# A change to a kernel

A Trainium2 kernel in raw Bass. Each change is traced through the code before it is run; then its result is given, and at the end why.

## The inputs

From the reference program:

~~~python
kernel_name = 'mk_adaln_d2_jaxref_r8_8f4403'
~~~

The reference program's inputs, by name, type and shape:

~~~text
L0_attn_x: float32 [2, 1024, 128]
L0_attn_w_qkv: float32 [384, 128]
L0_attn_w_proj: float32 [128, 128]
L0_attn_b_proj: float32 [128]
L0_attn_lambda_q1: float32 [4]
L0_attn_lambda_k1: float32 [4]
L0_attn_lambda_q2: float32 [4]
L0_attn_lambda_k2: float32 [4]
L0_attn_sub_norm_w: float32 [8]
L0_ffn_Wqkv: float32 [6, 128, 3072]
L0_ffn_q_scale: float32 [6, 64]
L0_ffn_k_scale: float32 [6, 64]
L0_ffn_Wo: float32 [6, 1024, 128]
L0_ffn_ln_g: float32 [6, 128]
L0_ffn_ln_b: float32 [6, 128]
L0_ffn_W1: float32 [6, 128, 682]
L0_ffn_b1: float32 [6, 682]
L0_ffn_W2: float32 [6, 341, 128]
L0_ffn_b2: float32 [6, 128]
L0_c: float32 [2, 128]
L0_wmod: float32 [128, 768]
L1_attn_Wq: float32 [128, 1024]
L1_attn_Wk: float32 [128, 1024]
L1_attn_Wv: float32 [128, 1024]
L1_attn_Wo: float32 [1024, 128]
L1_attn_bo: float32 [128]
L1_ffn_router_indices: int32 [256, 2]
L1_ffn_routing_weights: float32 [256, 8]
L1_ffn_gate_up_proj: float32 [8, 128, 256]
L1_ffn_gate_up_proj_bias: float32 [8, 256]
L1_ffn_down_proj: float32 [8, 128, 128]
L1_ffn_down_proj_bias: float32 [8, 128]
L1_c: float32 [2, 128]
L1_wmod: float32 [128, 768]
~~~

## The kernel

This version passes the check below. Parts that the changes do not touch are left out, as marked.

~~~python
from contextlib import ExitStack
import numpy as np
import concourse.bass as bass
from concourse import mybir
ALU = mybir.AluOpType
ACT = mybir.ActivationFunctionType
AX = mybir.AxisListType
F32 = mybir.dt.float32
BF16 = mybir.dt.bfloat16
I32 = mybir.dt.int32
ds = bass.ds
P = 128
D = 128
BATCHES, N = 2, 1024
TILES_PER_BATCH = N // P
# ... lines 16 to 18 left out
HEADS_B, DH, W = 16, 64, 32
# ... lines 20 to 25 left out
GROUPS = BATCHES * N // GROUP
HEADS_A, HD_A = 16, 4
VD_A = 2 * HD_A
MAPS = BATCHES * HEADS_A * 2
# ... lines 30 to 35 left out
TERMS = 6
TERMS_Q = ("hi", "hi", "mid", "mid", "hi", "lo")
TERMS_K = ("hi", "mid", "hi", "mid", "lo", "hi")
RING = 4
PAIRS_A = MAPS // 2
# ... lines 41 to 44 left out
ROUTED = 256
# ... lines 46 to 49 left out
    half = np.arange(0, DH, 2, dtype=np.float32)
# ... lines 51 to 66 left out
    before = np.where(k >= a, 0.0, -1e30)
# ... lines 68 to 74 left out
def layer_norm(nc, tag, res, src, dst, scale, shift, groups, width, eps, update=None, staggered=False):
    mean_mat, ident = res["mean_mat"], res["ident"]
    chunks = width // P
    with nc.cleanup_on_exit(), ExitStack() as ctx:
        def sb(name, shape, dt=F32):
            return ctx.enter_context(nc.sbuf_tensor(tag + name, shape, dt))
        def sem(name):
            return nc.alloc_semaphore(tag + name)
# ... lines 83 to 102 left out
        def _(pe):
# ... lines 104 to 108 left out
            for n in range(len(groups)):
# ... lines 110 to 118 left out
                for c in range(chunks):
                    last_mm = pe.matmul(ps_spread[n % 2][:, P * c:P * c + P], inv_sd[n % 2][:, c:c + 1].to_broadcast([P, P]), ident[:], start=True, stop=True)
                last_mm.then_inc(spread_ready, 1)
        @block.scalar
        def _(act):
# ... lines 124 to 131 left out
        def _(dve):
# ... lines 133 to 139 left out
            def centre(n):
# ... lines 141 to 144 left out
                dve.tensor_tensor(centred[n % 2][:], src[:, at:at + width], ps_mean[n % 2][:, 0:width], ALU.subtract).then_inc(centred_ready, 1)
# ... lines 146 to 165 left out
def load_and_modulate(nc, res, x_in, consts_in, c_in, wmod_in):
    x, ident, mod = res["x"], res["ident"], res["mod"]
    with nc.cleanup_on_exit(), ExitStack() as ctx:
        def sb(name, shape, dt=F32):
            return ctx.enter_context(nc.sbuf_tensor("p_" + name, shape, dt))
        def sem(name):
            return nc.alloc_semaphore("p_" + name)
# ... lines 173 to 195 left out
        def _(sp):
            sp.dma_start(ident[:], consts_in["ident"]).then_inc(ident_in, 16)
# ... lines 198 to 205 left out
        def _(pool):
# ... lines 207 to 215 left out
        def _(act):
# ... lines 217 to 223 left out
        def _(pe):
            pe.wait_ge(ident_in, 16)
            pe.wait_ge(x_loaded, 16)
            for n in range(GROUPS):
                if n >= 2:
                    pe.wait_ge(held, n - 1)
                for c in range(4):
                    last_mm = pe.transpose(ps_x[n % 2][:, P * c:P * c + P], tokens[:, 4 * n + c, :], ident[:])
# ... lines 232 to 238 left out
        def _(dve):
# ... lines 240 to 246 left out
            dve.tensor_copy(res["ident_b"][:], ident[:]).then_inc(steps, 1)
# ... lines 248 to 261 left out
def project_maps(nc, res, h, ins):
    ident = res["ident"]
    terms_q, terms_k, v_aug = res["terms_q"], res["terms_k"], res["v_aug"]
    with nc.cleanup_on_exit(), ExitStack() as ctx:
        def sb(name, shape, dt=F32):
            return ctx.enter_context(nc.sbuf_tensor("q_" + name, shape, dt))
        def sem(name):
            return nc.alloc_semaphore("q_" + name)
# ... lines 270 to 298 left out
        def _(sp):
# ... lines 300 to 306 left out
            for i, (to, names) in enumerate(((terms_q, TERMS_Q), (terms_k, TERMS_K))):
                rows = to.rearrange("(b m) (d t) n -> t b (m d) n", b=BATCHES, t=TERMS)
# ... lines 309 to 311 left out
                for t, name in enumerate(names):
                    for b in range(BATCHES):
                        sp.dma_start(rows[t, b], split[name][i][:, b * N:b * N + N]).then_inc(terms_out, 16)
            sp.wait_ge(terms_out, 16 * 2 * TERMS * BATCHES)
        @block.gpsimd
        def _(pool):
            pool.memset(v_aug[:], 1.0).then_inc(ones_set, 1)
        @block.tensor
        def _(pe):
            pe.wait_ge(loaded, 32)
            for i in range(4):
                last_mm = pe.transpose(ps_w[:, i, :], w_rows[:, i, :], ident[:])
# ... lines 324 to 340 left out
        def _(act):
            for G in range(2 * GROUPS):
# ... lines 343 to 345 left out
                act.activation(split["hi"][i][:, cols], ps_qk[G % 2][:], ACT.Copy).then_inc(hi_ready, 1)
                act.wait_ge(rest_ready, G + 1)
                act.activation(split["mid"][i][:, cols], rest[G % 2][:], ACT.Copy).then_inc(mid_ready, 1)
            act.wait_ge(ones_set, 1)
            for n in range(GROUPS):
                act.wait_ge(v_ready, n + 1)
                act.activation(v_aug[:, 4 * n:4 * n + 4, :, 0:VD_A], ps_v[n % 2][:].rearrange("p c (h e) -> p c h e", e=VD_A), ACT.Copy).then_inc(v_held, 1)
# ... lines 353 to 355 left out
        def _(dve):
            dve.wait_ge(w_turned, 1)
            dve.tensor_copy(w_t[:], ps_w[:, 0:3, :]).then_inc(w_held, 1)
            for G in range(2 * GROUPS):
# ... lines 360 to 364 left out
                dve.tensor_tensor(rest[G % 2][:], ps_qk[G % 2][:], split["hi"][i][:, cols], ALU.subtract).then_inc(rest_ready, 1)
                dve.wait_ge(mid_ready, G + 1)
                dve.tensor_tensor(split["lo"][i][:, cols], rest[G % 2][:], split["mid"][i][:, cols], ALU.subtract).then_inc(lo_ready, 1)
# ... lines 368 to 370 left out
            dve.tensor_reduce(lam_sums[:], lam_products[:], AX.X, ALU.add).then_inc(lam_steps, 1)
            dve.wait_ge(exps_ready, 1)
            dve.tensor_tensor(res["minus_lam"][:], lam_exps[:, 1:2], lam_exps[:, 0:1], ALU.subtract).then_inc(lam_steps, 1)
# ... lines 374 to 378 left out
def join_maps(nc, res):
    x, joined, head_mean, ident = res["x"], res["joined"], res["head_mean"], res["ident"]
    with nc.cleanup_on_exit(), ExitStack() as ctx:
        def sb(name, shape, dt=F32):
            return ctx.enter_context(nc.sbuf_tensor("j_" + name, shape, dt))
        def sem(name):
            return nc.alloc_semaphore("j_" + name)
# ... lines 386 to 423 left out
        def _(pool):
            pool.memset(eps[:], EPS_A * SHRINK * SHRINK).then_inc(eps_set, 1)
        @block.vector
        def _(dve):
# ... lines 428 to 457 left out
                dve.tensor_tensor(x[:, at:at + GROUP], x[:, at:at + GROUP], gated[n % 2][:], ALU.add).then_inc(x_ready, 1)
            invert(0)
            for n in range(GROUPS):
                join(n)
                if n + 1 < GROUPS:
                    invert(n + 1)
                keep(n)
                dve.wait_ge(kept_spread, n + 1)
                if n >= 2:
                    dve.wait_ge(y_ready, n - 1)
                dve.tensor_tensor(normed[n % 2][:], diff[n % 2][:], ps_kept[:], ALU.mult).then_inc(normed_ready, 1)
                if n >= 1:
                    update(n - 1)
            update(GROUPS - 1)
        @block.scalar
        def _(act):
            def widen(n):
                act.wait_ge(inv_ready, n + 1)
                if n >= 2:
                    act.wait_ge(inv_spread, n - 1)
                act.activation(inv_wide[n % 2][:].rearrange("p s c h e -> p (s c h) e"),
                               inv[n % 2][:].rearrange("p s c h -> p (s c h)").unsqueeze(2).to_broadcast([P, 2 * CH * HEADS_A, VD_A]), ACT.Copy).then_inc(inv_widened, 1)
            act.wait_ge(eps_set, 1)
            widen(0)
            for n in range(GROUPS):
                b = n // 2
                act.wait_ge(clipped_ready, n + 1)
                if n >= 2:
                    act.wait_ge(ms_ready, n - 1)
                act.activation(square[n % 2][:], clipped[n % 2][:], ACT.Square, scale=SHRINK).then_inc(square_ready, 1)
                if n + 1 < GROUPS:
                    widen(n + 1)
                act.wait_ge(ms_ready, n + 1)
                if n >= 2:
                    act.wait_ge(inv_rms_ready, n - 1)
                act.activation(rms[n % 2][:], ps_ms[:], ACT.Sqrt, bias=eps[:, 0:1]).then_inc(rms_ready, 1)
                act.wait_ge(y_ready, n + 1)
                if n >= 2:
                    act.wait_ge(x_ready, n - 1)
                act.activation(gated[n % 2][:], ps_y[:], ACT.Identity, scale=res["mod"][:, 0, 2, b:b + 1], bias=res["gated_bias"][:, b:b + 1]).then_inc(gated_ready, 1)
        @block.tensor
        def _(pe):
            head_column = head_mean[:, ::VD_A]
            def denominators_of(n):
                b, lo = n // 2, (n % 2) * GROUP
                if n >= 1:
                    pe.wait_ge(inv_ready, n)
                for side in range(2):
                    for c in range(CH):
                        last_mm = pe.matmul(ps_den[:, side, c, :], joined[b][:, 1, side, lo + P * c:lo + P * c + P], head_column, start=True, stop=True)
                last_mm.then_inc(den_turned, 1)
                pe.wait_ge(inv_widened, n + 1)
                if n >= 1:
                    pe.wait_ge(mean_ready, n)
                for side in range(2):
                    for c in range(CH):
                        last_mm = pe.matmul(ps_inv[:, side, P * c:P * c + P], inv_wide[n % 2][:, side, c].rearrange("p h e -> p (h e)"),
                                            ident[:], start=True, stop=True)
                last_mm.then_inc(inv_spread, 1)
            denominators_of(0)
            for n in range(GROUPS):
                if n + 1 < GROUPS:
                    denominators_of(n + 1)
                pe.wait_ge(square_ready, n + 1)
                if n >= 1:
                    pe.wait_ge(kept_ready, n)
                for c in range(CH):
                    last_mm = pe.matmul(ps_ms[:, c, :], square[n % 2][:, P * c:P * c + P], head_column, start=True, stop=True)
                last_mm.then_inc(ms_ready, 1)
                pe.wait_ge(kept_ready, n + 1)
                if n >= 1:
                    pe.wait_ge(normed_ready, n)
                for c in range(CH):
                    last_mm = pe.matmul(ps_kept[:, P * c:P * c + P], kept[n % 2][:, c].rearrange("p h e -> p (h e)"),
                                        ident[:], start=True, stop=True)
                last_mm.then_inc(kept_spread, 1)
                pe.wait_ge(normed_ready, n + 1)
                if n >= 1:
                    pe.wait_ge(gated_ready, n)
# ... lines 537 to 542 stand in the diff
        def pb(name, shape, dt=F32):
            return ctx.enter_context(nc.psum_tensor("a_" + name, shape, dt))
        def sem(name):
            return nc.alloc_semaphore("a_" + name)
# ... lines 547 to 582 stand in the diff
            def operands(p):
                slot = p % RING
                for side in range(2):
                    for copy in range(2):
                        lo = group(side, copy)
                        sp.dma_start(q_op[slot][lo:lo + ROWS, :], terms_q[2 * p + side]).then_inc(operands_in[slot], 16)
# ... lines 589 to 605 stand in the diff
                            lo = group(side, half) + VD_A * kind
                            sp.dma_start(joined[b][at:at + VD_A, kind, side, 512 * half:512 * half + 512],
                                         outT[p % 2][lo:lo + VD_A, :]).then_inc(out_sent[p % 2], 16)
            for p in range(RING - 1):
                sp.wait_ge(ones_set, p + 1)
                operands(p)
            rows(0)
            for p in range(PAIRS_A):
# ... lines 614 to 626 stand in the diff
        @block.gpsimd
# ... lines 628 to 654 stand in the diff
                p, qt, side = u // UNITS, u % UNITS // 2, u % 2
                slot = p % RING
                if u % UNITS == 0:
# ... lines 658 to 742 stand in the diff
    y, z, ident, ident_b, mean_mat = res["y"], res["z"], res["ident"], res["ident_b"], res["mean_mat"]
    rope_base, band, inner_tile = res["rope_base"], res["band"], res["inner_tile"]
    PAIRS = HEADS_B // 2
    with nc.cleanup_on_exit(), ExitStack() as ctx:
        def sb(name, shape, dt=F32):
            return ctx.enter_context(nc.sbuf_tensor("b_" + name, shape, dt))
        def pb(name, shape, dt=F32):
            return ctx.enter_context(nc.psum_tensor("b_" + name, shape, dt))
        def sem(name):
            return nc.alloc_semaphore("b_" + name)
        w_qkv = sb("w_qkv", [P, 2 * 3 * INNER])
        w_o = sb("w_o", [P, PAIRS, D])
        w_1 = sb("w_1", [P, 2 * MLP])
        w_2 = sb("w_2", [P, 3, D])
        bias_1 = sb("bias_1", [P, 6])
        vecs = sb("vecs", [P, 3])
        head_scale = sb("head_scale", [P, 4, DH])
        rope = sb("rope", [P, 2 * 4 * TILES_PER_BATCH, DH])
        xs = [sb(f"xs{i}", [P, P]) for i in range(2)]
        square_q = sb("square_q", [P, INNER])
        square_k = sb("square_k", [P, INNER])
        rot_q = sb("rot_q", [P, HEADS_B, DH])
        rot_k = sb("rot_k", [P, HEADS_B, DH])
        turned_q = sb("turned_q", [P, HEADS_B, DH])
        turned_k = sb("turned_k", [P, HEADS_B, DH])
        norm2 = sb("norm2", [P, 2 * HEADS_B])
        unused = sb("unused", [P, 1])
        norm = sb("norm", [P, 2 * HEADS_B])
        floored = sb("floored", [P, 2 * HEADS_B])
        inv_norm = sb("inv_norm", [P, 2 * HEADS_B])
        qT = sb("qT", [P, PAIRS, P])
        kT = [sb(f"kT{i}", [P, PAIRS, 2, W + P]) for i in range(2)]
        v = [sb(f"v{i}", [P, INNER]) for i in range(2)]
        v_edge = [sb(f"v_edge{i}", [P, INNER]) for i in range(2)]
        probs = sb("probs", [P, HEADS_B, 2, W])
        row_max = sb("row_max", [P, HEADS_B])
        row_sum = sb("row_sum", [P, HEADS_B])
        inv_sum = sb("inv_sum", [P, HEADS_B])
        packed = sb("packed", [P, HEADS_B, W])
        probsT = sb("probsT", [P, HEADS_B, P])
        edgeT = sb("edgeT", [P, HEADS_B, W])
        ones = sb("ones", [P, HEADS_B])
        outT = sb("outT", [P, PAIRS, P])
        centred = sb("centred", [P, GROUP])
        square_z = sb("square_z", [P, GROUP])
        sd = sb("sd", [P, GROUP // P])
        inv_sd = sb("inv_sd", [P, GROUP // P])
        scaled = sb("scaled", [P, GROUP])
        xn = sb("xn", [P, 2, GROUP])
        gelu = sb("gelu", [P, 3, GROUP])
        gated = sb("gated", [P, 3, GROUP])
        psQ = pb("psQ", [P, INNER])
        psK = pb("psK", [P, INNER])
        psS = pb("psS", [P, INNER])
        psD = [pb(f"psD{i}", [P, 512]) for i in range(2)]
        ps_gate = [psQ[:, 0:512], psQ[:, 512:1024], psK[:, 0:512]]
        ps_up = [psK[:, 512:1024], psS[:, 0:512], psS[:, 512:1024]]
        ps_norm = [psS[:, 512:1024], psD[1][:]]
        ps_y = [psD[0][:], psK[:, 0:512]]
        zeroed = sem("zeroed")
        w_qkv_in = sem("w_qkv_in")
        w_o_in = sem("w_o_in")
        scales_in = sem("scales_in")
        w_mlp_in = sem("w_mlp_in")
        rope_ready = sem("rope_ready")
        xs_ready = sem("xs_ready")
        q_ready = sem("q_ready")
        k_ready = sem("k_ready")
        v_half = sem("v_half")
        v_held = sem("v_held")
        v_edge_in = sem("v_edge_in")
        square_q_ready = sem("square_q_ready")
        square_k_ready = sem("square_k_ready")
        norm2_ready = sem("norm2_ready")
        norm_ready = sem("norm_ready")
        floored_ready = sem("floored_ready")
        inv_norm_ready = sem("inv_norm_ready")
        parts_q_ready = sem("parts_q_ready")
# ... lines 821 to 833 left out
        exp_ready = sem("exp_ready")
# ... lines 835 to 860 left out
        T8 = TILES_PER_BATCH
        LAST = DEPTH - 1
        TABLES = 4 * T8
        def tile_at(b, s, lag):
            return (b * T8 + s - lag) % TILES if isinstance(s, int) else b * T8 + s - lag
        def column(t):
            return t * P + t // T8 + 1
        def first_half(l, b):
            return isinstance(l, int) and l == 0 and b == 0
        def stream(eng, step, middle=None, mlp=None):
            def half(l, b, first=False):
                step(l, b, 0, 0, (0,) if first else (0, 1, 2))
                at = l * TILES + b * T8
                if first:
# ... lines 875 to 879 left out
                if mlp and not first:
                    mlp(l - 1 + b, 1 - b, at + 2, at)
                with eng.Fori(1, T8 // 2) as turn:
# ... lines 883 to 897 left out
        def _(sp):
            def load_qkv(l, slot):
                at = slot * 3 * INNER
# ... lines 901 to 921 left out
            def step(l, b, s, par, lags, ahead=None):
                if 0 in lags:
                    T = l * TILES + b * T8 + s
# ... lines 925 to 946 left out
        def _(pool):
# ... lines 948 to 956 left out
            for b in range(BATCHES):
                pool.memset(y[64:P, column(b * T8):column(b * T8) + 1], 0.0).then_inc(zeroed, 1)
# ... lines 959 to 961 left out
            def tables(l):
                pool.wait_ge(scales_in, 16 * 6 * (l + 1))
                for i in range(4):
                    pool.tensor_tensor(rope[:, ds(l % 2 * TABLES + i * T8, T8), :], rope_base[:, i],
                                       head_scale[:, i:i + 1, :].to_broadcast([P, T8, DH]), ALU.mult).then_inc(rope_ready, 1)
# ... lines 967 to 969 left out
            def step(l, b, s, par, lags, ahead=None):
                T = l * TILES + b * T8 + s
# ... lines 972 to 980 left out
                if 2 in lags:
# ... lines 982 to 990 left out
                    for j in (2, 3):
                        rows = slice(W * j, W * j + W)
                        pool.tensor_tensor(probsT[W * j - W:W * j, :, rows], packed[rows], ones[rows].unsqueeze(2).to_broadcast([W, HEADS_B, W]),
                                           ALU.mult).then_inc(high_back_ready, 1)
                        pool.wait_ge(high_back_ready, 2 * (T - 2) + j - 1)
                if 0 in lags:
# ... lines 997 to 1000 left out
                    elif 2 in lags:
                        pool.wait_ge(y_ready, GROUPS * l + 2 * b - 2)
                    add(rot_q, turned_q, parts_q_ready, sum_q_ready)
                    tokens_of((b * T8 + s + 1) % TILES, 1 - par)
# ... lines 1005 to 1016 left out
        def _(act):
# ... lines 1018 to 1029 left out
            def step(l, b, s, par, lags, ahead=None):
                T = l * TILES + b * T8 + s
                if 1 in lags:
                    act.wait_ge(scores_ready, T - 1)
                    act.wait_ge(kT_held, 4 * (T - 1))
                    act.activation(kT[1 - par][:, :, :, 0:W].rearrange("p a s k -> p (a s) k"),
                                   kT[par][:, :, :, P:P + W].rearrange("p a s k -> p (a s) k"),
                                   ACT.Copy, scale=inner_tile[:, ds(tile_at(b, s, 1), 1)]).then_inc(kT_old, 1)
                    for half in range(2):
                        act.wait_ge(qT_half, 2 * (T - 1) + half + 1)
                        act.activation(qT[:, 4 * half:4 * half + 4, :].rearrange("p a b -> p (a b)"), psD[half][:], ACT.Copy).then_inc(qT_held, 1)
                if 2 in lags:
                    act.wait_ge(packed_ready, T - 1)
                    act.wait_ge(out_half, 2 * (T - 2))
                    act.activation(edgeT[P - W:P], packed[0:W], ACT.Copy).then_inc(low_back_ready, 1)
                    act.activation(probsT[0:W, :, W:2 * W], packed[W:2 * W], ACT.Copy).then_inc(low_back_ready, 1)
# ... lines 1046 to 1049 left out
                if 1 in lags:
                    for half in range(2):
                        act.wait_ge(kT_half, 2 * (T - 1) + half + 1)
                        for side in range(2):
                            rows = slice(64 * side, 64 * side + 64)
                            act.activation(kT[1 - par][rows, 4 * half:4 * half + 4, side, W:W + P],
                                           psD[half][rows, :].rearrange("p (a b) -> p a b", b=P), ACT.Copy).then_inc(kT_held, 1)
# ... lines 1057 to 1062 left out
                def out_copy(half):
                    act.wait_ge(wo_ready, T - 2)
                    act.wait_ge(out_half, 2 * (T - 2) + half + 1)
                    act.activation(outT[:, 4 * half:4 * half + 4, :].rearrange("p a b -> p (a b)"), psD[half][:], ACT.Copy).then_inc(outT_held, 1)
                if 1 in lags:
                    act.activation(unused[:], res["eps"][:, 0:1], ACT.Exp)
                if 2 in lags:
                    out_copy(0)
                if 1 in lags:
                    act.wait_ge(shifted_ready, T)
                    act.activation(probs[:], probs[:], ACT.Exp, scale=QK_SCALE).then_inc(exp_ready, 1)
                if 2 in lags:
                    out_copy(1)
# ... lines 1076 to 1078 left out
                if 0 in lags:
# ... lines 1080 to 1082 left out
                    for half in range(2):
                        act.wait_ge(v_half, 2 * T + half + 1)
                        act.activation(v[par][:, 512 * half:512 * half + 512], psD[half][:], ACT.Copy).then_inc(v_held, 1)
# ... lines 1086 to 1099 left out
        def _(pe):
# ... lines 1101 to 1112 left out
            def spread(l, b, n):
                pe.wait_ge(inv_sd_ready, l * GROUPS + 2 * b + n + 1)
                for c in range(GROUP // P):
                    last_mm = pe.matmul(ps_norm[n][:, P * c:P * c + P], inv_sd[:, c:c + 1].to_broadcast([P, P]), ident[:], start=True, stop=True)
                last_mm.then_inc(spread_ready, 1)
            def step(l, b, s, par, lags, ahead=None):
                T = l * TILES + b * T8 + s
# ... lines 1120 to 1122 left out
                def turn(src, unit, held, done):
                    pe.wait_ge(unit, T)
                    for half in range(2):
                        if held is not None:
                            pe.wait_ge(held, 2 * (T - 1) + half + 1)
                        for pair in range(4 * half, 4 * half + 4):
                            last_mm = pe.transpose(psD[half][:, P * (pair % 4):P * (pair % 4) + P],
                                                   src[:, 2 * pair:2 * pair + 2, :].rearrange("p a b -> p (a b)"), ident[:])
# ... lines 1131 to 1151 left out
                if 1 in lags:
                    if 2 in lags:
                        pe.wait_ge(z_ready, T - 2)
                    for half in range(2):
                        pe.matmul(psS[:, 512 * half:512 * half + 512].rearrange("p (a b) -> p a b", b=2 * W), ident_b[:],
# ... lines 1157 to 1168 left out
                if 2 in lags:
# ... lines 1170 to 1178 left out
                    for half in range(2):
                        for pair in range(4 * half, 4 * half + 4):
                            for side in range(2):
                                head = 2 * pair + side
                                rows = slice(64 * side, 64 * side + 64)
                                at = P * (pair % 4)
                                pe.matmul(psD[half][rows, at:at + P], v[par][:, DH * head:DH * head + DH], probsT[:, head, :],
                                          start=(pair % 4 == 0), stop=False, skip_group_check=True)
                        for pair in range(4 * half, 4 * half + 4):
                            for side in range(2):
                                head = 2 * pair + side
                                rows = slice(64 * side, 64 * side + 64)
                                at = P * (pair % 4)
                                last_mm = pe.matmul(psD[half][rows, at:at + W], v_edge[par][:, DH * head:DH * head + DH], edgeT[:, head, :],
                                                    start=False, stop=True, skip_group_check=True)
                        last_mm.then_inc(out_half, 1)
                if ahead:
# ... lines 1196 to 1198 left out
                    mean(ahead[0], ahead[1], 0, ahead[2] - T8 // 2)
                if 0 in lags:
                    for half in range(2):
                        if 2 in lags:
                            pe.wait_ge(outT_held, 2 * (T - 2) + half + 1)
                        elif 1 in lags:
# ... lines 1205 to 1209 left out
                if 2 in lags:
# ... lines 1211 to 1217 left out
                    for pair in range(PAIRS):
                        last_mm = pe.matmul(psS[:, 0:P], w_o[:, pair, :], outT[:, pair, :], start=(pair == 0), stop=(pair == PAIRS - 1))
# ... lines 1220 to 1256 left out
        def _(dve):
            dve.wait_ge(zeroed, 10)
            def centre(l, b, n):
# ... lines 1260 to 1264 left out
                dve.tensor_tensor(centred[:], z[:, at:at + GROUP], ps_norm[n], ALU.subtract).then_inc(centred_ready, 1)
# ... lines 1266 to 1275 left out
            def step(l, b, s, par, lags, ahead=None):
                T = l * TILES + b * T8 + s
                def rotary_cos(ps, rot, parts, halfT, tab):
                    dve.wait_ge(halfT, 2 * T)
                    dve.tensor_tensor(rot[:], ps[:].rearrange("p (h d) -> p h d", d=DH),
                                      rope[:, ds(l % 2 * TABLES + tab * T8 + s, 1), :].to_broadcast([P, HEADS_B, DH]), ALU.mult).then_inc(parts, 1)
                def rotary_sin(ps, turned, parts, tab):
                    swapped = ps[:].rearrange("p (h s d) -> p h s d", s=2, d=DH // 2)[:, :, ::-1, :]
                    table = rope[:, ds(l % 2 * TABLES + (tab + 1) * T8 + s, 1), :].to_broadcast([P, HEADS_B, DH]).rearrange("p h (s d) -> p h s d", s=2)
                    dve.tensor_tensor(turned[:].rearrange("p h (s d) -> p h s d", s=2), swapped, table, ALU.mult).then_inc(parts, 1)
                def squared_norm(squares, squared, lo):
                    dve.wait_ge(squared, T + 1)
                    dve.tensor_reduce(norm2[:, lo:lo + HEADS_B], squares[:].rearrange("p (h d) -> p h d", d=DH), AX.X, ALU.add).then_inc(norm2_ready, 1)
# ... lines 1289 to 1296 left out
                if 1 in lags:
                    dve.wait_ge(scores_ready, T)
                    scores = psS[:].rearrange("p (h k) -> p h k", k=2 * W)
                    dve.tensor_reduce(row_max[:], scores, AX.X, ALU.max).then_inc(max_ready, 1)
# ... lines 1301 to 1306 left out
                if 1 in lags:
# ... lines 1308 to 1310 left out
                    rows = probs[:].rearrange("p h c k -> p h (c k)")
                    dve.tensor_tensor(rows, scores, row_max[:].unsqueeze(2).to_broadcast([P, HEADS_B, 2 * W]), ALU.subtract).then_inc(shifted_ready, 1)
# ... lines 1313 to 1317 left out
                if 1 in lags:
                    dve.wait_ge(exp_ready, T)
                    dve.tensor_reduce(row_sum[:], rows, AX.X, ALU.add).then_inc(sum_ready, 1)
# ... lines 1321 to 1334 left out
                if 1 in lags:
# ... lines 1336 to 1341 left out
                    for j in range(P // W):
                        rows = slice(W * j, W * j + W)
                        dve.transpose(probsT[rows, :, rows], probs[rows, :, 1, :]).then_inc(probsT_ready, 1)
                        if j == 0 and ahead:
                            scale(ahead[0], ahead[1], 0)
                elif ahead:
# ... lines 1348 to 1372 left out
def linear_attention(nc, res, h, wts, before):
    x, ident, causal, mod = res["x"], res["ident"], res["causal"], res["mod"]
    PAIRS = HEADS_C // 2
    AUG = DH + 1
    with nc.cleanup_on_exit(), ExitStack() as ctx:
        def sb(name, shape, dt=F32):
            return ctx.enter_context(nc.sbuf_tensor("c_" + name, shape, dt))
        def pb(name, shape, dt=F32):
            return ctx.enter_context(nc.psum_tensor("c_" + name, shape, dt))
        def sem(name):
            return nc.alloc_semaphore("c_" + name)
# ... lines 1384 to 1402 left out
        with nc.Block() as loads:
            @loads.sync
            def _(sp):
# ... lines 1406 to 1412 left out
        ps_out = [pb(f"ps_out{i}", [P, 512]) for i in range(2)]
# ... lines 1414 to 1450 left out
        def _(pool):
# ... lines 1452 to 1463 left out
        def _(pe):
            def step(eng, turn, par, lags, steady):
                g = 2 * turn + par
                prev = 1 - par
                for j in range(4):
# ... lines 1469 to 1495 left out
                    if 1 in lags:
# ... lines 1497 to 1503 left out
                        for pair in (2 * j, 2 * j + 1):
                            lo = 2 * AUG * (pair % 2)
                            eng.matmul(ps_out[j % 2][:, lo:lo + 2 * AUG], qT[prev][:, pair, :],
                                       state[prev][:, pair].rearrange("p s e -> p (s e)"), start=True, stop=False, skip_group_check=True)
                            for side in range(2):
                                last_mm = eng.matmul(ps_out[j % 2][:, lo + AUG * side:lo + AUG * side + AUG], products[j % 2][:, 2 * (pair % 2) + side, :],
                                                     v[prev][:, 2 * pair + side, :], start=False, stop=True, skip_group_check=True)
                        last_mm.then_inc(out_ready, 1)
                    if 2 in lags:
# ... lines 1513 to 1515 left out
                        for i in range(2):
                            last_mm = eng.transpose(ps_turn[:, P * i:P * i + P],
                                                    attn[par][:, 4 * j + 2 * i:4 * j + 2 * i + 2, :].rearrange("p a b -> p (a b)"), ident[:])
                        last_mm.then_inc(turned, 1)
                if 1 in lags:
# ... lines 1521 to 1523 left out
                    for half in range(2):
                        eng.wait_ge(attn_ready, 4 * (g - 1) + 3 + half)
                        for head in range(8):
                            pair, side = divmod(head, 2)
                            lo = DH * (8 * half + head)
                            last_mm = eng.matmul(ps_out[half][DH * side:DH * side + DH, AUG * pair:AUG * pair + AUG],
# ... lines 1530 to 1540 left out
        def _(act):
            act.wait_ge(ones_set, 2)
            def step(eng, turn, par, lags, steady):
                g = 2 * turn + par
                for j in range(4):
                    if 0 in lags and j == 3:
                        if steady:
                            eng.wait_ge(state_ready, 2 * (g - 1))
                        for half in range(2):
                            eng.wait_ge(proj_ready, 8 * g + 7 + half)
                            eng.activation(v[par][:, 8 * half:8 * half + 8, 0:DH], ps_proj[half][:].rearrange("p (h e) -> p h e", e=DH), ACT.Copy).then_inc(v_held, 1)
                    if 2 in lags:
                        eng.wait_ge(turned, 4 * (g - 2) + j + 1)
                        eng.wait_ge(wo_ready, g - 2)
                        eng.activation(attnT[:, 2 * j:2 * j + 2, :].rearrange("p a b -> p (a b)"), ps_turn[:], ACT.Copy).then_inc(attnT_held, 1)
# ... lines 1556 to 1562 left out
        def _(dve):
# ... lines 1564 to 1566 left out
            def normalise(eng, T, j, par):
                eng.wait_ge(out_ready, 4 * T + j + 1)
                sums = ps_out[j % 2][:, 0:4 * AUG].rearrange("p (h e) -> p h e", e=AUG)
# ... lines 1570 to 1573 left out
            def step(eng, turn, par, lags, steady):
# ... lines 1575 to 1581 left out
                for j in range(4):
# ... lines 1583 to 1591 left out
                    if 0 in lags and j < 3:
# ... lines 1593 to 1598 left out
                        for half in range(2):
# ... lines 1600 to 1603 left out
                            elif j == 1:
                                for side in range(2):
                                    rows = slice(DH * side, DH * side + DH)
                                    eng.tensor_scalar(kT[par][rows, cols, side, :], ps_proj[half][rows, :].rearrange("p (a b) -> p a b", b=P),
# ... lines 1608 to 1610 left out
                if 1 in lags:
                    normalise(eng, T, 3, prev)
                    for half in range(2):
                        eng.wait_ge(state_ready, 2 * T + half + 1)
                        for side in range(2):
                            rows = slice(DH * side, DH * side + DH)
                            to = state[prev][rows, 4 * half:4 * half + 4, side, :]
                            eng.tensor_tensor(to, to, ps_out[half][rows, 0:4 * AUG].rearrange("p (a e) -> p a e", e=AUG), ALU.add).then_inc(state_added, 1)
            peeled(step)(dve)
def experts(nc, res, h, wts, before):
    x, ident = res["x"], res["ident"]
    PARTS = ROUTED // P
    tokens = slice(1, 1 + ROUTED)
    with nc.cleanup_on_exit(), ExitStack() as ctx:
        def sb(name, shape, dt=F32):
            return ctx.enter_context(nc.sbuf_tensor("d_" + name, shape, dt))
        def pb(name, shape, dt=F32):
            return ctx.enter_context(nc.psum_tensor("d_" + name, shape, dt))
        def sem(name):
            return nc.alloc_semaphore("d_" + name)
# ... lines 1631 to 1635 left out
        chosen_i = sb("chosen_i", [P, PARTS, TOP_K], I32)
        chosen = sb("chosen", [P, PARTS, TOP_K])
        router = sb("router", [P, PARTS, EXPERTS])
        numbers = sb("numbers", [P, EXPERTS])
        picked = sb("picked", [P, PARTS, TOP_K, EXPERTS])
        weight = sb("weight", [P, PARTS, EXPERTS])
# ... lines 1642 to 1650 left out
        with nc.Block() as loads:
            @loads.sync
            def _(sp):
# ... lines 1654 to 1663 left out
        ps_out = pb("ps_out", [P, ROUTED])
# ... lines 1665 to 1684 left out
        def _(pool):
# ... lines 1686 to 1695 left out
        def _(pe):
            pe.wait_ge(loaded, 64)
            for i in range(2):
                last_mm = pe.transpose(ps_small[:, EXPERTS * i:EXPERTS * i + EXPERTS], bias_rows[:, i::2], ident[0:EXPERTS, 0:EXPERTS])
            last_mm.then_inc(small_turned, 1)
            def expert_in(e):
# ... lines 1702 to 1708 left out
                if e == 0:
                    pe.wait_ge(router_steps, 2 * PARTS * TOP_K)
                for c in range(PARTS):
                    last_mm = pe.matmul(ps_weight[s][:, P * c:P * c + P], weight[:, c, e:e + 1].to_broadcast([P, P]), ident[:], start=True, stop=True)
# ... lines 1713 to 1716 left out
            for c in range(PARTS):
                last_mm = pe.transpose(ps_small[0:EXPERTS, P * c:P * c + P], weight[:, c, :], ident[:])
# ... lines 1719 to 1722 left out
            pe.matmul(ps_out[:], bias_out[:], weightT[:], start=True, stop=False)
            for e in range(EXPERTS):
                pe.wait_ge(inter_ready, e + 1)
                pe.matmul(ps_out[:], w_out[:, e, :], inter[e % 2][:], start=False, stop=(e == EXPERTS - 1)).then_inc(out_ready, 1)
# ... lines 1727 to 1729 left out
        def _(act):
# ... lines 1731 to 1736 left out
        def _(dve):
# ... lines 1738 to 1742 left out
            for k in range(TOP_K):
                for c in range(PARTS):
# ... lines 1745 to 1772 left out
            dve.scalar_tensor_tensor(out=x[:, tokens], in0=ps_out[:], scalar=res["mod"][:, 1, 5, 0:1], in1=x[:, tokens],
                                     op0=ALU.mult, op1=ALU.add).then_inc(x_ready, 1)
def store(nc, res, out):
    x, ident = res["x"], res["ident"]
    with nc.cleanup_on_exit(), ExitStack() as ctx:
        rows = [ctx.enter_context(nc.sbuf_tensor(f"o_rows{n}", [P, 4, D], F32)) for n in range(GROUPS)]
# ... lines 1779 to 1784 left out
        def _(pe):
            for n in range(GROUPS):
                for c in range(4):
                    at = group_column(n) + P * c
                    last_mm = pe.transpose(ps_rows[n][:, c, :], x[:, at:at + P], ident[:])
                last_mm.then_inc(turned, 1)
        @block.vector
        def _(dve):
            for n in range(GROUPS):
                dve.wait_ge(turned, n + 1)
                dve.tensor_copy(rows[n][:], ps_rows[n][:]).then_inc(held, 1)
        @block.sync
        def _(sp):
            for n in range(GROUPS):
                b, lo = n // 2, (n % 2) * GROUP
                sp.wait_ge(held, n + 1)
                sp.dma_start(out[b, lo:lo + GROUP, :].rearrange("(c p) d -> p c d", p=P), rows[n][:]).then_inc(sent, 16)
            sp.wait_ge(sent, 16 * GROUPS)
def build(nc, ins, consts, out):
    terms_q = nc.dram_tensor("terms_q", [MAPS, HD_A * TERMS, N], BF16).ap()
    terms_k = nc.dram_tensor("terms_k", [MAPS, HD_A * TERMS, N], BF16).ap()
    with ExitStack() as ctx:
        def sb(name, shape, dt=F32):
            return ctx.enter_context(nc.sbuf_tensor(name, shape, dt))
        res = {
            "x": sb("x", [P, STATE]), "y": sb("y", [P, STATE]), "z": sb("z", [P, STATE]),
            "mod": sb("mod", [P, 2, 6, BATCHES]),
            "ident": sb("ident", [P, P]), "ident_b": sb("ident_b", [P, P], BF16),
# ... lines 1813 to 1820 left out
        with ExitStack() as inner:
            def sb_a(name, shape, dt=F32):
                return inner.enter_context(nc.sbuf_tensor(name, shape, dt))
# ... lines 1824 to 1848 left out
def shape_constants():
    same = np.kron(np.eye(HEADS_A), np.ones((VD_A, VD_A)))
    return {
        "ident": np.eye(P, dtype=np.float32),
# ... lines 1853 to 1872 left out
~~~

## The check

Each version is built for the chip and then run in the instruction-level simulator with its race detector on. The run must end, and the outputs must be finite and agree with the reference within bounds. A version can fail by a data race, a semaphore race, a deadlock, NaN or inf, wrong values, a read of memory that it has not written, or a refusal by the build. The simulator fills memory that was never written with NaN and refuses most reads of bytes that still belong to an earlier tile.

## Change 1, to the kernel above

~~~diff
--- before.py
+++ after.py
@@ -537,6 +537,7 @@
                 pe.matmul(ps_y[:], res["w_proj"][:], normed[n % 2][:], start=True, stop=True).then_inc(y_ready, 1)
 def attention_maps(nc, res):
     terms_q, terms_k, v_aug, joined, ident = res["terms_q"], res["terms_k"], res["v_aug"], res["joined"], res["ident"]
+    ident_b = res["ident_b"]
     with nc.cleanup_on_exit(), ExitStack() as ctx:
         def sb(name, shape, dt=F32):
             return ctx.enter_context(nc.sbuf_tensor("a_" + name, shape, dt))
@@ -547,36 +548,49 @@
         T8 = TILES_PER_BATCH
         ROWS = HD_A * TERMS
         UNITS = 2 * T8
-        LEAD = 6
+        LEAD = 9
         HALVES = 4 * T8
+        PARTS = 2 * T8
         SLOTS = 18
         EXPS = exp_of(HALVES * PAIRS_A - 1) + 1
+        WARM = 24
+        WARM_SLOTS = (8,)
         q_op = [sb(f"q_op{i}", [P, N], BF16) for i in range(RING)]
         k_op = [sb(f"k_op{i}", [P, N], BF16) for i in range(RING)]
         expT = sb("expT", [P, SLOTS * 512])
-        minus_max = [sb(f"minus_max{i}", [P, UNITS]) for i in range(2)]
-        max_hi = [sb(f"max_hi{i}", [UNITS, P], BF16) for i in range(2)]
-        max_lo = [sb(f"max_lo{i}", [UNITS, P], BF16) for i in range(2)]
+        minus_max = [sb(f"minus_max{i}", [P, 2, 2, T8]) for i in range(2)]
+        max_hi = [sb(f"max_hi{i}", [P, 2, T8], BF16) for i in range(2)]
+        max_rows = [sb(f"max_rows{i}", [4 * T8, P], BF16) for i in range(2)]
         outT = [sb(f"outT{i}", [P, 512]) for i in range(2)]
         ps_max = [pb(f"ps_max{i}", [P, N]) for i in range(2)]
         ps_scoresT = pb("ps_scoresT", [P, 3 * 512])
         ps_out = pb("ps_out", [P, 512])
-        ps_row = ps_max[1][0:UNITS, 0:P]
+        ps_row = ps_scoresT[0:4 * T8, 1024:1024 + P]
         ones_set = sem("ones_set")
         operands_in = [sem(f"operands_in{i}") for i in range(RING)]
         max_scores = sem("max_scores")
         max_taken = sem("max_taken")
-        row_turned = sem("row_turned")
         max_hi_ready = sem("max_hi_ready")
         max_lo_ready = sem("max_lo_ready")
+        row_turned = sem("row_turned")
+        row_held = sem("row_held")
         row_in = [sem(f"row_in{i}") for i in range(RING)]
         scoresT_ready = sem("scoresT_ready")
         exp_ready = sem("exp_ready")
-        pv_done = sem("pv_done")
+        part_weighed = sem("part_weighed")
         out_held = sem("out_held")
         out_sent = [sem(f"out_sent{i}") for i in range(2)]
         def group(side, copy):
             return 32 * (2 * side + copy)
+        def slot_of_unit(u):
+            i = u - UNITS - LEAD
+            return 4 * (i // 3) + 1 + i % 3
+        def slot_of_part(w):
+            return 4 * (w // 3) + 5 + w % 3
+        turn_at = {}
+        for p in range(1, PAIRS_A):
+            turn_at[(slot_of_unit(UNITS * p + UNITS - 1) + 4) // 2 * 2 + 1] = p
+        part_at = {slot_of_part(w): w for w in range(PARTS * PAIRS_A)}
         block = ctx.enter_context(nc.Block())
         @block.sync
         def _(sp):
@@ -589,17 +603,15 @@
                         sp.dma_start(k_op[slot][lo:lo + ROWS, :], terms_k[2 * p + side]).then_inc(operands_in[slot], 16)
             def rows(p):
                 slot = p % RING
-                sp.wait_ge(max_hi_ready, p + 1)
-                sp.wait_ge(max_lo_ready, p + 1)
+                sp.wait_ge(row_held, p + 1)
                 for side in range(2):
                     for copy in range(2):
                         lo = group(side, copy) + ROWS
-                        sp.dma_start(q_op[slot][lo:lo + 1, :], max_hi[p % 2][T8 * side:T8 * side + T8, :]).then_inc(row_in[slot], 16)
-                        sp.dma_start(q_op[slot][lo + 1:lo + 2, :], max_lo[p % 2][T8 * side:T8 * side + T8, :]).then_inc(row_in[slot], 16)
+                        sp.dma_start(q_op[slot][lo:lo + 2, :], max_rows[p % 2][2 * T8 * side:2 * T8 * side + 2 * T8, :]).then_inc(row_in[slot], 16)
             def store(p):
                 b, head = divmod(p, HEADS_A)
                 at = VD_A * head
-                sp.wait_ge(out_held, p + 1)
+                sp.wait_ge(out_held, 2 * p + 2)
                 for side in range(2):
                     for half in range(2):
                         for kind in range(2):
@@ -614,13 +626,13 @@
                 if p == 0:
                     sp.wait_ge(ones_set, RING)
                 else:
-                    sp.wait_ge(pv_done, T8 * p)
+                    sp.wait_ge(part_weighed, PARTS * p)
                 if p + RING - 1 < PAIRS_A:
                     operands(p + RING - 1)
+                if p + 1 < PAIRS_A:
+                    rows(p + 1)
                 if p >= 1:
                     store(p - 1)
-                if p + 1 < PAIRS_A:
-                    rows(p + 1)
             store(PAIRS_A - 1)
             for done in out_sent:
                 sp.wait_ge(done, 128 * PAIRS_A // 2)
@@ -628,27 +640,45 @@
         def _(pool):
             for t in k_op:
                 pool.memset(t[:], 1.0).then_inc(ones_set, 1)
+            for p in range(PAIRS_A):
+                pool.wait_ge(max_taken, UNITS * (p + 1))
+                if p >= 2:
+                    pool.wait_ge(max_lo_ready, p - 1)
+                pool.tensor_copy(max_hi[p % 2][:], minus_max[p % 2][:, :, 0, :]).then_inc(max_hi_ready, 1)
+                pool.wait_ge(max_hi_ready, p + 1)
+                pool.tensor_tensor(minus_max[p % 2][:, :, 1, :], minus_max[p % 2][:, :, 0, :], max_hi[p % 2][:], ALU.subtract).then_inc(max_lo_ready, 1)
         @block.scalar
         def _(act):
-            def out_copy(p):
-                act.wait_ge(pv_done, T8 * (p + 1))
+            def row_copy(p):
+                act.wait_ge(row_turned, p + 1)
                 if p >= 2:
+                    act.wait_ge(row_in[(p - 2) % RING], 64 * ((p - 2) // RING + 1))
+                act.activation(max_rows[p % 2][:], ps_row, ACT.Copy).then_inc(row_held, 1)
+            def out_copy(p, part):
+                act.wait_ge(part_weighed, PARTS * p + PARTS - 1 + part)
+                if p >= 2 and part == 0:
                     act.wait_ge(out_sent[p % 2], 128 * (p // 2))
-                act.activation(outT[p % 2][:], ps_out[:], ACT.Copy).then_inc(out_held, 1)
-            copied = 0
+                act.activation(outT[p % 2][:, 256 * part:256 * part + 256], ps_out[:, 256 * part:256 * part + 256], ACT.Copy).then_inc(out_held, 1)
+            def out_copy_of(w):
+                if w % PARTS >= PARTS - 2:
+                    out_copy(w // PARTS, w % PARTS - (PARTS - 2))
+            row_copy(0)
             for e in range(EXPS):
                 first = 3 * (e // 2) + 2 * (e % 2)
                 size = min(2 - e % 2, HALVES * PAIRS_A - first)
                 end = first + size
+                if e in turn_at:
+                    row_copy(turn_at[e])
                 act.wait_ge(scoresT_ready, end)
                 if end > SLOTS:
-                    act.wait_ge(pv_done, (end - 1 - SLOTS) // 4 + 1)
+                    act.wait_ge(part_weighed, 2 * ((end - 1 - SLOTS) // 4 + 1))
                 to, at = 512 * (first % SLOTS), 512 * (first % 3)
                 act.activation(expT[:, to:to + 512 * size], ps_scoresT[:, at:at + 512 * size], ACT.Exp, scale=SCALE_A).then_inc(exp_ready, 1)
-                if end >= HALVES * (copied + 1) + 8:
-                    out_copy(copied)
-                    copied += 1
-            out_copy(PAIRS_A - 1)
+                if e in part_at:
+                    out_copy_of(part_at[e])
+            for w in range(PARTS * PAIRS_A):
+                if slot_of_part(w) >= EXPS:
+                    out_copy_of(w)
         @block.tensor
         def _(pe):
             def max_scores_of(u):
@@ -658,85 +688,73 @@
                     pe.wait_ge(operands_in[slot], 128 * (p // RING + 1))
                 if u >= 2:
                     pe.wait_ge(max_taken, u - 1)
-                if u % UNITS == 1 and p >= 1:
-                    pe.wait_ge(max_lo_ready, p)
                 for half in range(2):
                     lo = group(side, half)
                     last_mm = pe.matmul(ps_max[u % 2][:, 512 * half:512 * half + 512], q_op[slot][lo:lo + ROWS, P * qt:P * qt + P],
                                         k_op[slot][lo:lo + ROWS, 512 * half:512 * half + 512], start=True, stop=True)
                 last_mm.then_inc(max_scores, 1)
-                if u % UNITS == 0 and p >= 1:
-                    turn_row(p - 1)
             def turn_row(p):
-                pe.wait_ge(max_taken, UNITS * (p + 1))
-                pe.transpose(ps_row, minus_max[p % 2][:], ident[:]).then_inc(row_turned, 1)
-            def scores(p, kt, side, place):
-                slot = p % RING
-                for half in range(2):
-                    n = HALVES * p + 4 * kt + place + half
+                pe.wait_ge(max_lo_ready, p + 1)
+                pe.transpose(ps_row, minus_max[p % 2][:].rearrange("p s k t -> p (s k t)"), ident[:]).then_inc(row_turned, 1)
+            def scores(e):
+                first = 3 * (e // 2) + 2 * (e % 2)
+                for n in range(first, min(first + 2 - e % 2, HALVES * PAIRS_A)):
+                    p, kt, side, half = n // HALVES, n % HALVES // 4, 1 - n % 4 // 2, n % 2
+                    slot = p % RING
                     lo = group(side, half)
-                    if n >= 3:
-                        pe.wait_ge(exp_ready, exp_of(n - 3) + 1)
+                    if n % HALVES == 0:
+                        pe.wait_ge(row_in[slot], 64 * (p // RING + 1))
                     pe.matmul(ps_scoresT[:, 512 * (n % 3):512 * (n % 3) + 512], k_op[slot][lo:lo + ROWS + 2, P * kt:P * kt + P],
                               q_op[slot][lo:lo + ROWS + 2, 512 * half:512 * half + 512], start=True, stop=True).then_inc(scoresT_ready, 1)
-            def weigh(p, kt, part):
+            def weigh(w):
+                p, kt, part = w // PARTS, w % PARTS // 2, w % 2
                 b, head = divmod(p, HEADS_A)
                 n = HALVES * p + 4 * kt
                 if part == 0:
                     pe.wait_ge(exp_ready, exp_of(n + 3) + 1)
-                    if kt == 0 and p >= 1:
-                        pe.wait_ge(out_held, p)
+                if kt == 0 and p >= 1:
+                    pe.wait_ge(out_held, 2 * p - 1 + part)
                 for place, (side, half) in enumerate(((1, 0), (1, 1), (0, 0), (0, 1))):
                     lo = group(side, half)
                     at = 512 * ((n + place) % SLOTS) + 256 * part
                     last_mm = pe.matmul(ps_out[lo:lo + 32, 256 * part:256 * part + 256], v_aug[:, b * T8 + kt, head, :], expT[:, at:at + 256],
                                         start=(kt == 0 and part == 0), stop=(kt == T8 - 1), skip_group_check=True)
-                if part == 1:
-                    last_mm.then_inc(pv_done, 1)
-            for u in range(UNITS + LEAD):
+                last_mm.then_inc(part_weighed, 1)
+            def warm():
+                for _ in range(WARM):
+                    pe.matmul(ps_scoresT[:, 0:512], ident_b[:], k_op[0][:, 0:512], start=True, stop=True)
+            for u in range(UNITS + 2):
                 max_scores_of(u)
-            for p in range(PAIRS_A):
-                pe.wait_ge(row_in[p % RING], 128 * (p // RING + 1))
-                for kt in range(T8):
-                    u = UNITS * (p + 1) + LEAD + 2 * kt
-                    if u < UNITS * PAIRS_A:
-                        max_scores_of(u)
-                    elif u == UNITS * PAIRS_A:
-                        turn_row(PAIRS_A - 1)
-                    scores(p, kt, 1, 0)
-                    if kt >= 2:
-                        weigh(p, kt - 2, 0)
-                    elif p >= 1:
-                        weigh(p - 1, T8 - 2 + kt, 0)
-                    if u < UNITS * PAIRS_A:
-                        max_scores_of(u + 1)
-                    scores(p, kt, 0, 2)
-                    if kt >= 2:
-                        weigh(p, kt - 2, 1)
-                    elif p >= 1:
-                        weigh(p - 1, T8 - 2 + kt, 1)
-            for kt in (T8 - 2, T8 - 1):
-                weigh(PAIRS_A - 1, kt, 0)
-                weigh(PAIRS_A - 1, kt, 1)
+            turn_row(0)
+            for u in range(UNITS + 2, UNITS + LEAD):
+                max_scores_of(u)
+            pe.wait_ge(row_held, 1)
+            u = UNITS + LEAD
+            for e in range(EXPS):
+                if e % 4 and u < UNITS * PAIRS_A:
+                    max_scores_of(u)
+                    u += 1
+                if e >= 2:
+                    pe.wait_ge(exp_ready, e - 1)
+                if e in WARM_SLOTS:
+                    warm()
+                if e in turn_at:
+                    turn_row(turn_at[e])
+                    pe.wait_ge(row_held, turn_at[e] + 1)
+                scores(e)
+                if e in part_at:
+                    weigh(part_at[e])
+            for w in range(PARTS * PAIRS_A):
+                if slot_of_part(w) >= EXPS:
+                    weigh(w)
         @block.vector
         def _(dve):
-            def row_out(p):
-                dve.wait_ge(row_turned, p + 1)
-                if p >= 2:
-                    dve.wait_ge(row_in[(p - 2) % RING], 128 * ((p - 2) // RING + 1))
-                dve.tensor_copy(max_hi[p % 2][:], ps_row).then_inc(max_hi_ready, 1)
-                dve.wait_ge(max_hi_ready, p + 1)
-                dve.tensor_tensor(max_lo[p % 2][:], ps_row, max_hi[p % 2][:], ALU.subtract).then_inc(max_lo_ready, 1)
             for u in range(UNITS * PAIRS_A):
                 p, qt, side = u // UNITS, u % UNITS // 2, u % 2
                 dve.wait_ge(max_scores, u + 1)
                 if u % UNITS == 0 and p >= 2:
                     dve.wait_ge(row_turned, p - 1)
-                at = T8 * side + qt
-                dve.tensor_reduce(minus_max[p % 2][:, at:at + 1], ps_max[u % 2][:], AX.X, ALU.max, negate=True).then_inc(max_taken, 1)
-                if u % UNITS == 0 and p >= 1:
-                    row_out(p - 1)
-            row_out(PAIRS_A - 1)
+                dve.tensor_reduce(minus_max[p % 2][:, side, 0, qt:qt + 1], ps_max[u % 2][:], AX.X, ALU.max, negate=True).then_inc(max_taken, 1)
 def exp_of(n):
     return 2 * (n // 3) + (n % 3 == 2)
 def local_blocks(nc, res, wts):
~~~

### Trace

1. The diff in order.
- `ident_b` is taken from `res`.
- LEAD becomes 9. PARTS=16 and WARM are added. `minus_max` becomes [P,2,2,8], `max_hi` [P,2,8], `max_rows` [32,P]. `ps_row` moves to `ps_scoresT[0:32, 1024:1152]`. `part_weighed` replaces `pv_done`, and `slot_of_unit`, `slot_of_part`, `turn_at`, `part_at` are added.
- SP: `rows` waits on `row_held` and sends four DMAs of two rows each. `store` waits for `2 * p + 2`. `rows` now precedes `store`.
- Pool: makes the high and low parts in SBUF.
- ACT: adds `row_copy`, and `out_copy` works in two column halves.
- PE: one loop over `e`, plus `warm`.
- DVE: only the reductions remain.

2. Constants. MAPS=64, PAIRS_A=32, UNITS=16, HALVES=32, so there are 1024 halves. `exp_of(1023)`=682, so EXPS=683. An even e covers two halves in banks 0 and 1 of `ps_scoresT`. An odd e covers one half in bank 2. e=682 holds half 1023 alone.

3. Space and shapes. PSUM stays at 8+6+2=16 KiB. SBUF shrinks: `max_lo` goes, `max_rows` takes its 512 bytes, `minus_max` grows by 128 bytes and `max_hi` falls from 512 to 64. The transpose takes [128,32] to [32,128] fp32. Rows are ordered (side, kind, qt). `max_rows[16*side:16*side+16]` is therefore eight high rows then eight low rows, 2048 elements, matching `q_op[lo:lo+2, :]`. Each DMA side keeps its partition in dim 0. Closed.

4. Are high and low still consistent? Pool writes bf16 `max_hi`, then puts fp32 `minus_max - max_hi` into kind 1. ACT's copy rounds kind 0 to bf16 again and rounds the low part. The row pair sums to the maximum as before. Pool touches SBUF only, with `pool.wait_ge(max_hi_ready, p + 1)` between its two instructions. `max_hi` reuse waits for `max_lo_ready` p-1, the reader of pair p-2.

5. Is `minus_max` overwritten too early? DVE at u=16p, p>=2, waits for `row_turned` p-1, the transpose of pair p-2. Pool's kind-1 write follows `max_taken` 16(p+1), which lies behind that wait. `turn_row(p)` waits for `max_lo_ready` p+1, so all 32 columns are written. Closed.

6. Does `ps_row` clash with scores in bank 2? `turn_at[1]`: unit 31 has slot 9, giving e=13. `turn_at[31]`: unit 511 has slot 649, giving 653. All are odd by construction. At e=13 PE waits for `exp_ready` 12, so exp 11, the last reader of bank 2, is done. PE then transposes, waits for `row_held` 2, and only then writes scores 13. ACT runs `row_copy(1)` after exp 12, whose scores were issued earlier. For pair 0 the turn precedes all scores. No race and no cycle.

7. Do rows arrive? Pair 1 starts at half 32, e=21. Its turn is at 13, and SP sends `rows(1)` in trip 0. Pair 2 starts at e=42. Its turn is at 35, and SP trip 1 needs `part_weighed` 16, whose w=15 has slot 25. Each grows by 21.33 per pair, so the margins hold. `row_in` counts 4*16=64 per use. The next use of a slot needs `row_held` four pairs later, behind the PE wait. `max_rows` reuse waits for the DMAs of pair p-2.

8. Does exp wait on a weigh issued later? At e=12, end=20, it needs `part_weighed` 2, slots 5 and 6. In general the needed part lies near slot e-5.7. Weigh w=0 at slot 5 needs exp 2, and general parts need about exp s-3. Weighs 509, 510 and 511 have slots 683, 685 and 686 and run in the tails of both engines. No deadlock.

9. Does SP's new order stall `out_copy`? `out_copy(p,0)`, near e=21.3p+24, needs `store(p-2)`, in SP trip p-1 behind `rows(p)`. That needs `row_copy(p)`, near 21.3p-8. Closed. `operands(p+3)` follows `part_weighed` 16p, and its first unit comes at about 21.3p+32. Closed.

10. `warm` at e=8 writes bank 0. PE has waited for `exp_ready` 7, so exp 6, reader of banks 0 and 1, is done. `k_op[0]` is fully written by the memset and the DMAs behind `operands_in[0]` 128. `ident_b` was written by `dve.tensor_copy(res["ident_b"][:], ident[:])` in the earlier stage. The following scores use `start=True`. Closed.

11. What orders `ps_out`, which is one bank of 512 fp32? ACT's `out_copy(p,0)` waits only for `PARTS * p + PARTS - 1`, that is w=16p+14. It reads columns 0:256 on all partitions. PE's weigh 16p+15 writes columns 256:512 of the same bank. For p=0: w=14 has slot 4*4+5+2=23 and w=15 has slot 25. ACT issues the copy after exp 23. PE at e=25 waits for `exp_ready` 24, meaning exps 0 to 23, which does not cover the copy after exp 23. Part 1 has no `exp_ready` wait, and `out_held` is awaited only at kt=0. Nothing orders the read against this write.

12. The reverse side: weigh w=16 (p=1, part 0) waits for `out_held` 1, only `out_copy(0,0)`. `out_copy(0,1)`, reading columns 256:512, may run while w=16 writes columns 0:256 with `start=True`. The removed code had `pe.wait_ge(out_held, p)` over a whole-bank copy and `pv_done` for all eight kt. That exclusion is gone.

13. Do disjoint columns save it? The four groups write all four quadrants and ACT reads all four. The Trainium skill's PSUM page states that two engines in one bank and quadrant collide even at disjoint columns, TensorE write against ScalarE read included. As plain bytes the two halves are ordered: w=17 waits for `out_held` 2. The start flag clears bits and keeps data, so values alone would survive. The bank conflict stays open.

14. Weighing. Rows, rings, semaphores and warm-up close on quoted lines. The one fault found is the unordered sharing of the `ps_out` bank by PE and ACT at each pair's end, first around e=23 to 25. If the detector judges by bytes alone the version passes. By bank, a data race is the forecast.

Verdict before the run: it fails with a data race (chance of passing: 45 in 100).

### Result

The version failed with a data race.

~~~text
PsumBankConflict: PSUM bank conflict (core 0): Activation READ(a_ps_out) and the earlier PE WRITE(a_ps_out) both use PSUM bank 7, partitions 0-31, and nothing orders them: the earlier instruction is PE instruction #308 and engine Activation is only synchronized with PE instructions through #300.
Prior Instruction I-4043 :  PE Matmult out=[dt.float32@a_ps_out_set+256:[[512, 32], [1, 256]]] in=[dt.float32@a_expT_set+6400:[[9216, 128], [1, 256]], dt.float32@v_aug_set+3584:[[8192, 128], [1, 32]]] start_tensor_calc=False stop_tensor_calc=True tile_size=(128, 32) tile_position=(0, 0) 
Current Instruction I-1519 : ACT Activation wait:S[a_part_weighed]>=15 out=[dt.float32@a_outT0_set:[[512, 128], [1, 256]]] in=[dt.float32@a_ps_out_set:[[512, 128], [1, 256]], 0, 1, 0] func=ActivationFunctionType.Copy  update:S[a_out_held]++1
~~~

## Trying a fix

Steps 11 to 13 found it. `a_ps_out` at +256 in PE #308 is a part-1 weigh, and Activation waits for `a_part_weighed` 15, the pair-0 copy of columns 0:256. Activation is synchronized only through #300. The bank has to belong to one engine in both directions.

~~~diff
--- before.py
+++ after.py
@@ -656,11 +656,12 @@
                 act.activation(max_rows[p % 2][:], ps_row, ACT.Copy).then_inc(row_held, 1)
             def out_copy(p, part):
-                act.wait_ge(part_weighed, PARTS * p + PARTS - 1 + part)
+                act.wait_ge(part_weighed, PARTS * p + PARTS)
                 if p >= 2 and part == 0:
                     act.wait_ge(out_sent[p % 2], 128 * (p // 2))
                 act.activation(outT[p % 2][:, 256 * part:256 * part + 256], ps_out[:, 256 * part:256 * part + 256], ACT.Copy).then_inc(out_held, 1)
             def out_copy_of(w):
-                if w % PARTS >= PARTS - 2:
-                    out_copy(w // PARTS, w % PARTS - (PARTS - 2))
+                if w % PARTS == PARTS - 1:
+                    for part in range(2):
+                        out_copy(w // PARTS, part)
             row_copy(0)
             for e in range(EXPS):
@@ -714,5 +715,5 @@
                     pe.wait_ge(exp_ready, exp_of(n + 3) + 1)
                 if kt == 0 and p >= 1:
-                    pe.wait_ge(out_held, 2 * p - 1 + part)
+                    pe.wait_ge(out_held, 2 * p)
                 for place, (side, half) in enumerate(((1, 0), (1, 1), (0, 0), (0, 1))):
                     lo = group(side, half)
~~~

Both copies now follow all sixteen parts, and the next pair's first weigh follows both copies, so neither engine enters the bank early. Copying after the exp at the slot of part 15 avoids a wait on a later PE turn. PE needs only earlier exps to reach that weigh. `out_held` still gains two per pair, as `store` expects, and no space changes. A fault later in the stage, hidden until now, is the remaining risk. Chance of passing: 88 in 100.

The patched version passed the check.

The run confirms that holding both copies until `PARTS * p + PARTS`, and the next pair until `out_held` `2 * p`, cures the conflict; no hunk was tested alone, and the patched version was not run on a chip. It gives up copying one column half beside weighing of the other. The part-1 wait repeats part 0's. "PE needs only earlier exps" is too narrow: `max_scores_of` also waits for `max_taken`.

## Why change 1 failed

The rule is that PE and ACT may not use one bank and quadrant of `ps_out` without an order between them, in either direction. Before the change, `pv_done` at `T8 * (p + 1)` put the whole-bank copy after all eight kt, and `pe.wait_ge(out_held, p)` held the next pair until it was done.

A chip is exposed too: the Trainium skill's PSUM page measures such colliding reads as mostly wrong.

The trace in hindsight. Step 11 decided it, with slots 23 and 25 recounted correctly. Step 14 left open whether the detector judges by bank or by bytes; the message settles bank and partitions. Step 12's reverse pair, w=16 against the second copy, is unordered by the code but not named by the message; the patched version closes it as well, because w=16 waits for `out_held` 2. Steps 11 to 13 hold.

To carry over. When a change splits one PSUM bank's evacuation so that a copy can start before the bank's last matmul, or the next matmul before the last copy, check order by bank and quadrant: disjoint columns do not separate any two of TensorE, ScalarE and VectorE.
